# A change to a kernel

A Trainium2 kernel in raw Bass. Each change is traced through the code before it is run; then its result is given, and at the end why.

## The inputs

The reference program's inputs, by name, type and shape:

~~~text
x: float32 [2, 256, 512]
ctx_4096: float32 [2, 512, 512]
g_xattn: float32 [1]
g_ffn: float32 [1]
L0_xattn_x1_scale: float32 [1]
L0_xattn_x1_zp: float32 [1]
L0_xattn_x2_scale: float32 [1]
L0_xattn_x2_zp: float32 [1]
L0_ffn_w_gate: float32 [1376, 512]
L0_ffn_w_up: float32 [1376, 512]
L0_ffn_w_down: float32 [512, 1376]
~~~

## The kernel

This version passes the check below.

~~~python
from contextlib import ExitStack
import concourse.bass as bass
from concourse import mybir
F32 = mybir.dt.float32
BF16 = mybir.dt.bfloat16
F16 = mybir.dt.float16
I16 = mybir.dt.int16
ALU = mybir.AluOpType
ACT = mybir.ActivationFunctionType
AX_X = mybir.AxisListType.X
P = 128
F16_ZERO = 1536.0
ROUND = 1.5 * 2.0**23 + 0x6600
QMID = 128.0
LEVELS = 127.0
LN_EPS = 1e-5
CLIP = 1e-5
ROW1 = 32
def gated_layer(nc, x, ctx, w_gate_t, w_up_t, w_down_t, params, out):
    B, S, H = x.shape
    K = ctx.shape[1]
    I = w_gate_t.shape[1]
    T = B * S // P
    TB = S // P
    C = H // P
    KC = K // P
    NB = -(-I // P)
    LAST = I - (NB - 1) * P
    IP = NB * P
    G = 3
    GW = -(-I // G)
    R = 5
    LOT = 6
    group = [(j * GW, min(I, (j + 1) * GW)) for j in range(G)]
    W_COUNT = float(I * H)
    assert K == H and H == 512 and LAST % 32 == 0 and TB == 2
    WARM = [20, 0, 10, 5, 6, 6]
    down_part = [(0, 4), (4, 8), (8, NB)]
    with ExitStack() as stack:
        def sb(name, shape, dt):
            return stack.enter_context(nc.sbuf_tensor(name, shape, dt))
        def psum(name, shape, dt):
            return stack.enter_context(nc.psum_tensor(name, shape, dt))
        def sem(name):
            return stack.enter_context(nc.semaphore(name))
        prm = sb("prm", [P, 6], F32)
        gates = sb("gates", [P, 2], F32)
        inv_s = sb("inv_s", [P, 2], F32)
        mid_z = sb("mid_z", [P, 2], F32)
        neg_d = sb("neg_d", [P, 2], F32)
        k_dd = sb("k_dd", [P, 1], F32)
        c_attn = sb("c_attn", [P, 2], F32)
        xs = sb("xs", [P, T, H], F32)
        xq32 = sb("xq32", [P, T, H], F32)
        xq16 = sb("xq16", [P, T, H], BF16)
        ctx32 = sb("ctx32", [P, B, KC, H], F32)
        ctxq = sb("ctxq", [P, B, KC, H], BF16)
        p1t = sb("p1t", [P, C, T * P], BF16)
        x2t = sb("x2t", [P, C, T * P], BF16)
        rank_l = sb("rank_l", [ROW1 + 1, T * P], F32)
        rank_r = sb("rank_r", [ROW1 + 1, B, H], F32)
        wg32 = sb("wg32", [P, C, I], F32)
        wu32 = sb("wu32", [P, C, I], F32)
        wd32 = sb("wd32", [P, NB, H], F32)
        wgq = sb("wgq", [P, C, I], BF16)
        wuq = sb("wuq", [P, C, I], BF16)
        wdq = sb("wdq", [P, NB, H], BF16)
        relu_sq = sb("relu_sq", [P, T, I], F32)
        prod = sb("prod", [P, 2, IP], F32)
        prod_t = sb("prod_t", [P, 2, NB, P], BF16)
        junk_c = sb("junk_c", [P, 1], F32)
        eps_c = sb("eps_c", [P, 1], F32)
        round_c = sb("round_c", [P, 1], F32)
        id_bf = sb("id_bf", [P, P], BF16)
        id_f16 = sb("id_f16", [P, P], F16)
        ones_bf = sb("ones_bf", [P, ROW1 + 1], BF16)
        ones_32 = sb("ones_32", [P, P], F32)
        zeros = sb("zeros", [P, 512], BF16)
        stats = sb("stats", [P, 2, T, 6], F32)
        mv = sb("mv", [P, 2, T, 2], F32)
        ln = sb("ln", [P, 2, 8, T], F32)
        amax = sb("amax", [P, T], F32)
        isx = sb("isx", [P, T], F32)
        gated_f = sb("gated_f", [P, T], F32)
        gq = sb("gq", [P, 4, T], F32)
        c_out = sb("c_out", [P, T], F32)
        part = sb("part", [P, 3, C], F32)
        wmean = sb("wmean", [P, 3], F32)
        winv = sb("winv", [P, 3], F32)
        w_gu = sb("w_gu", [P, 2], F32)
        k_down = sb("k_down", [P, 1], F32)
        ring = [psum(f"ring{i}", [P, 512], F32) for i in range(R)]
        bank_t = [psum(f"bank_t{i}", [P, 1024], F16) for i in range(2)]
        bank_o = psum("bank_o", [P, 512], F32)
        row_bank = ring[T]
        def turned(t, dt):
            return bank_t[t % 2][:].bitcast(dt)[:, 0:C * P]
        prm_in = sem("prm_in")
        x_in = [sem(f"x_in{b}") for b in range(B)]
        ctx_in = [sem(f"ctx_in{i}") for i in range(2 * B)]
        w_in = [[sem(f"w{n}_in{i}") for i in range(C if n < 2 else len(down_part))] for n in range(3)]
        out_done = sem("out_done")
        consts_ready = sem("consts_ready")
        zeros_ready = sem("zeros_ready")
        pool_step = sem("pool_step")
        tanh_ready = sem("tanh_ready")
        prm_ready = sem("prm_ready")
        dve_step = sem("dve_step")
        var_ready = sem("var_ready")
        root_ready = sem("root_ready")
        norm1_ready = sem("norm1_ready")
        x_rounded = sem("x_rounded")
        x_rounded_act = sem("x_rounded_act")
        ctx_rounded_act = sem("ctx_rounded_act")
        ctx_rounded_pool = sem("ctx_rounded_pool")
        ctxq_ready = sem("ctxq_ready")
        xq_ready = sem("xq_ready")
        turned_ready = sem("turned_ready")
        p1t_ready = sem("p1t_ready")
        rows_ready = sem("rows_ready")
        rank_ready = sem("rank_ready")
        attn_ready = sem("attn_ready")
        x1_ready = sem("x1_ready")
        centred = sem("centred")
        x2_rounded = sem("x2_rounded")
        turned2_ready = sem("turned2_ready")
        x2t_ready = sem("x2t_ready")
        part_ready = sem("part_ready")
        total_ready = sem("total_ready")
        winv_ready = sem("winv_ready")
        w_rounded = [sem(f"w{n}_rounded") for n in range(3)]
        w_rounded_act = [sem(f"w{n}_rounded_act") for n in range(2)]
        wq_ready = [sem(f"w{n}q_ready") for n in range(3)]
        gate_ready = sem("gate_ready")
        relu_ready = sem("relu_ready")
        square_act = sem("square_act")
        square_dve = sem("square_dve")
        up_ready = sem("up_ready")
        prod_ready = sem("prod_ready")
        pscale_ready = sem("pscale_ready")
        prod_rounded = sem("prod_rounded")
        prod_turned = sem("prod_turned")
        prod_t_ready = sem("prod_t_ready")
        down_ready = sem("down_ready")
        out_ready = sem("out_ready")
        x_dram = x.rearrange("b (t p) h -> p b t h", p=P)
        out_dram = out.rearrange("b (t p) h -> p (b t) h", p=P)
        ctx_dram = ctx.rearrange("b (c p) n -> b p c n", p=P)
        gu_dram = [w.rearrange("(c p) i -> c p i", p=P) for w in (w_gate_t, w_up_t)]
        gu_32, gu_q = (wg32, wu32), (wgq, wuq)
        w_q16 = [w[:].bitcast(I16) for w in (wgq, wuq, wdq)]
        def piece(view, n, j):
            if n < 2:
                return view[:, :, group[j][0]:group[j][1]]
            return view[:, down_part[j][0]:down_part[j][1], :]
        def half_ctx(i):
            return i // 2, slice((i % 2) * KC // 2, (i % 2 + 1) * KC // 2)
        def blocks_of_lot(h):
            return (0, LOT) if h == 0 else (LOT, NB)
        round_on = [["dve", "act", "dve"], ["dve", "act", "dve"], ["pool", "pool", "pool"]]
        sum_on = [["act"] * 4, ["act", "act", "dve", "act"], ["act"] * 3]
        def rounded_before(n, j):
            return round_on[n][:j + 1].count(round_on[n][j])
        def round_weights(eng, n, j):
            return eng.tensor_scalar(piece(w_q16[n], n, j), piece((wg32, wu32, wd32)[n], n, j),
                                     winv[:, n:n + 1], 0.0, ALU.mult, ALU.add)
        def summed(n, i):
            if n < 2:
                return gu_32[n][:, i, :], gu_q[n][:, i, :]
            lo, hi = down_part[i]
            return wd32[:, lo:hi, :], wdq[:, lo:hi, :]
        def weights_landed(eng, n, i):
            eng.wait_ge(w_in[n][i], 32 if (n, i) == (2, len(down_part) - 1) else 16)
        block = stack.enter_context(nc.Block())
        @block.sync
        def _(sp):
            for b in range(B):
                sp.dma_start(xs[:, b * TB:(b + 1) * TB, :], x_dram[:, b]).then_inc(x_in[b], 16)
            for i in range(2 * B):
                b, rows = half_ctx(i)
                sp.dma_start(ctx32[:, b, rows, :], ctx_dram[b][:, rows, :]).then_inc(ctx_in[i], 16)
            for n in range(2):
                for c in range(C):
                    sp.dma_start(gu_32[n][:, c, :], gu_dram[n][c]).then_inc(w_in[n][c], 16)
            full = w_down_t[0:(NB - 1) * P].rearrange("(n p) h -> p n h", p=P)
            for i, (lo, hi) in enumerate(down_part):
                end = min(hi, NB - 1)
                sp.dma_start(wd32[:, lo:end, :], full[:, lo:end, :]).then_inc(w_in[2][i], 16)
            sp.dma_start(wd32[0:LAST, NB - 1, :], w_down_t[(NB - 1) * P:I, :]).then_inc(w_in[2][-1], 16)
            for t in range(T):
                sp.wait_ge(out_ready, t + 1)
                sp.dma_start(out_dram[:, t, :], xs[:, t, :]).then_inc(out_done, 16)
            sp.wait_ge(out_done, 16 * T)
        @block.gpsimd
        def _(pool):
            g = nc.gpsimd
            g.memset(eps_c[:], LN_EPS)
            g.memset(round_c[:], ROUND)
            g.memset(part[:], 0.0)
            g.memset(ones_bf[:], 1.0)
            g.memset(id_bf[:], 0.0)
            g.memset(id_f16[:], 0.0)
            g.memset(rank_l[:], 0.0)
            g.memset(rank_r[:], 0.0)
            g.memset(ones_32[:], 1.0).then_inc(pool_step, 1)
            pool.wait_ge(pool_step, 1)
            for eye in (id_bf, id_f16):
                last = g.affine_select(out=eye[:], in_=eye[:], compare_op=ALU.not_equal, fill=1.0, base=0,
                                       pattern=[[-1, P]], channel_multiplier=1)
            last.then_inc(pool_step, 1)
            pool.wait_ge(pool_step, 2)
            g.memset(rank_l[0:1, :], 1.0).then_inc(pool_step, 1)
            pool.wait_ge(pool_step, 3)
            g.memset(rank_r[ROW1:ROW1 + 1], 1.0).then_inc(pool_step, 1)
            pool.wait_ge(pool_step, 4)
            g.memset(wd32[LAST:P, NB - 1, :], 0.0).then_inc(pool_step, 1)
            pool.wait_ge(pool_step, 5)
            for i in range(2):
                last = g.memset(prod[:, i, I:IP], ROUND)
            last.then_inc(consts_ready, 1)
            pool.wait_ge(prm_ready, 1)
            for i in (1, 3):
                b, rows = half_ctx(i)
                pool.wait_ge(ctx_in[i], 16)
                g.tensor_scalar(ctxq[:, b, rows, :].bitcast(I16), ctx32[:, b, rows, :], inv_s[:, 1:2],
                                neg_d[:, 1:2], ALU.mult, ALU.add).then_inc(ctx_rounded_pool, 1)
            for j in range(len(down_part)):
                if j == 0:
                    pool.wait_ge(winv_ready, 3)
                round_weights(g, 2, j).then_inc(w_rounded[2], 1)
        @block.scalar
        def _(act):
            s = nc.scalar
            act.dma_start(prm[:], params.partition_broadcast(P)).then_inc(prm_in, 16)
            act.wait_ge(prm_in, 16)
            s.activation(gates[:], prm[:, 0:2], ACT.Tanh).then_inc(tanh_ready, 1)
            act.wait_ge(consts_ready, 1)
            s.activation(junk_c[:], eps_c[:], ACT.Sqrt)
            def sum_weights(n, i):
                weights_landed(act, n, i)
                src, dst = summed(n, i)
                s.activation(dst, src, ACT.Abs, accum_out=part[:, n, i:i + 1]).then_inc(part_ready, 1)
            def round_ctx(i):
                b, rows = half_ctx(i)
                act.wait_ge(ctx_in[i], 16)
                s.activation(ctxq[:, b, rows, :].bitcast(I16), ctx32[:, b, rows, :], ACT.Identity,
                             bias=neg_d[:, 1:2], scale=inv_s[:, 1:2]).then_inc(ctx_rounded_act, 1)
            def rank_rows(b):
                act.wait_ge(rows_ready, b + 1)
                r1 = slice(ROW1, ROW1 + 1)
                s.activation(rank_l[r1, b * S:(b + 1) * S], bank_o[r1, 0:S], ACT.Identity,
                             bias=k_dd[r1, :], scale=mid_z[r1, 1:2])
                s.activation(rank_r[0:1, b, :], row_bank[0:1, :], ACT.Identity,
                             scale=mid_z[0:1, 0:1]).then_inc(rank_ready, 1)
            def centre(b):
                act.wait_ge(var_ready, b + 2)
                sl = slice(b * TB, (b + 1) * TB)
                s.activation(ln[:, 1, 1, sl], ln[:, 1, 0, sl], ACT.Sqrt).then_inc(root_ready, 1)
                for t in range(b * TB, (b + 1) * TB):
                    s.activation(xq32[:, t, :], xs[:, t, :], ACT.Identity,
                                 bias=ln[:, 1, 2, t:t + 1]).then_inc(centred, 1)
            def gate_relu(t):
                for j, (lo, hi) in enumerate(group):
                    use = t * G + j
                    act.wait_ge(gate_ready, use + 1)
                    s.activation(relu_sq[:, t, lo:hi], ring[use % R][:, 0:hi - lo],
                                 ACT.Relu).then_inc(relu_ready, 1)
            def gate_square(t):
                act.wait_ge(relu_ready, (t + 1) * G)
                s.activation(relu_sq[:, t, :], relu_sq[:, t, :], ACT.Square).then_inc(square_act, 1)
            def round_gate_up(n, j):
                act.wait_ge(winv_ready, n + 1)
                s.activation(piece(w_q16[n], n, j), piece(gu_32[n], n, j), ACT.Copy,
                             scale=winv[:, n:n + 1]).then_inc(w_rounded_act[n], 1)
            def round_product(t):
                act.wait_ge(pscale_ready, t + 1)
                s.activation(prod[:, t % 2, 0:I], prod[:, t % 2, 0:I], ACT.Identity,
                             bias=round_c[:], scale=gq[:, 2, t:t + 1]).then_inc(prod_rounded, 1)
            def keep_product(t, h):
                act.wait_ge(prod_turned, 2 * t + h + 1)
                if h == 0 and t >= 2:
                    act.wait_ge(down_ready, t - 1)
                lo, hi = blocks_of_lot(h)
                s.activation(prod_t[:, t % 2, lo:hi, :],
                             bank_t[h][:, 0:(hi - lo) * P].rearrange("p (n q) -> p n q", q=P),
                             ACT.Copy, bias=-F16_ZERO).then_inc(prod_t_ready, 1)
            act.wait_ge(var_ready, 1)
            s.activation(ln[:, 0, 1, :], ln[:, 0, 0, :], ACT.Sqrt).then_inc(root_ready, 1)
            act.wait_ge(prm_ready, 1)
            round_ctx(0)
            act.wait_ge(norm1_ready, 1)
            for t in range(TB, T):
                s.activation(xq16[:, t, :].bitcast(I16), xs[:, t, :], ACT.Identity,
                             bias=ln[:, 0, 6, t:t + 1], scale=ln[:, 0, 5, t:t + 1]).then_inc(x_rounded_act, 1)
            round_ctx(2)
            sum_weights(0, 0)
            rank_rows(0)
            rank_rows(1)
            sum_weights(0, 1)
            centre(0)
            sum_weights(0, 2)
            centre(1)
            sum_weights(0, 3)
            round_gate_up(0, 1)
            sum_weights(1, 0)
            gate_relu(0)
            sum_weights(1, 1)
            gate_relu(1)
            sum_weights(1, 3)
            gate_relu(2)
            round_gate_up(1, 1)
            sum_weights(2, 0)
            gate_relu(3)
            gate_square(2)
            sum_weights(2, 1)
            gate_square(3)
            sum_weights(2, 2)
            for t in range(T):
                round_product(t)
                keep_product(t, 0)
                keep_product(t, 1)
        @block.vector
        def _(dve):
            v = nc.vector
            steps = [0]
            def mark(ins):
                steps[0] += 1
                ins.then_inc(dve_step, 1)
                return steps[0]
            def link(ins):
                dve.wait_ge(dve_step, mark(ins))
            def stats_of(m, t):
                return mark(v.bn_stats(stats[:, m, t, :], xs[:, t, :]))
            v.memset(zeros[:], 0.0).then_inc(zeros_ready, 1)
            dve.wait_ge(x_in[0], 16)
            for t in range(TB):
                stats_of(0, t)
            dve.wait_ge(prm_in, 16)
            v.reciprocal(inv_s[:], prm[:, 2:4])
            v.tensor_scalar(neg_d[:], prm[:, 4:6], -QMID, None, ALU.add)
            mids = mark(v.tensor_scalar(mid_z[:], prm[:, 4:6], -1.0, QMID, ALU.mult, ALU.add))
            s1s2 = mark(v.tensor_scalar(c_attn[:, 0:1], prm[:, 2:3], prm[:, 3:4], None, ALU.mult))
            dve.wait_ge(dve_step, mids)
            v.tensor_scalar(k_dd[:], mid_z[:, 0:1], mid_z[:, 1:2], float(K), ALU.mult, ALU.mult)
            dve.wait_ge(tanh_ready, 1)
            dve.wait_ge(dve_step, s1s2)
            v.tensor_tensor(c_attn[:, 1:2], c_attn[:, 0:1], gates[:, 0:1], ALU.mult).then_inc(prm_ready, 1)
            dve.wait_ge(x_in[1], 16)
            for t in range(TB, T):
                last = stats_of(0, t)
            dve.wait_ge(dve_step, last)
            for t in range(T):
                last = v.bn_aggr(mv[:, 0, t, :], stats[:, 0, t, :])
            link(last)
            def newton(m, sl, between=()):
                w = ln[:, m, :, sl]
                between = list(between)
                def step(ins):
                    n = mark(ins)
                    if between:
                        between.pop(0)()
                    dve.wait_ge(dve_step, n)
                step(v.reciprocal(w[:, 1], w[:, 1]))
                step(v.tensor_tensor(w[:, 3], w[:, 0], w[:, 1], ALU.mult))
                step(v.tensor_tensor(w[:, 3], w[:, 3], w[:, 1], ALU.mult))
                step(v.tensor_scalar(w[:, 3], w[:, 3], -0.5, 1.5, ALU.mult, ALU.add))
                step(v.tensor_tensor(w[:, 3], w[:, 3], w[:, 1], ALU.mult))
            every = slice(0, T)
            v.tensor_scalar(ln[:, 0, 0, :], mv[:, 0, :, 1], LN_EPS, None, ALU.add).then_inc(var_ready, 1)
            dve.wait_ge(root_ready, 1)
            newton(0, every)
            link(v.tensor_scalar(ln[:, 0, 5, :], ln[:, 0, 3, :], inv_s[:, 0:1], None, ALU.mult))
            link(v.tensor_tensor(ln[:, 0, 4, :], ln[:, 0, 5, :], mv[:, 0, :, 0], ALU.mult))
            v.tensor_scalar(ln[:, 0, 6, :], ln[:, 0, 4, :], -1.0, neg_d[:, 0:1], ALU.mult,
                            ALU.add).then_inc(norm1_ready, 1)
            dve.wait_ge(norm1_ready, 1)
            def round_x(t):
                v.tensor_scalar(xq16[:, t, :].bitcast(I16), xs[:, t, :], ln[:, 0, 5, t:t + 1],
                                ln[:, 0, 6, t:t + 1], ALU.mult, ALU.add).then_inc(x_rounded, 1)
            def clip_x(t):
                if t < TB:
                    dve.wait_ge(x_rounded, t + 1)
                else:
                    dve.wait_ge(x_rounded_act, t - TB + 1)
                v.tensor_scalar(xq16[:, t, :], xq16[:, t, :].bitcast(I16), -QMID, QMID - 1.0, ALU.max,
                                ALU.min).then_inc(xq_ready, 1)
            def clip_ctx(i):
                b, rows = half_ctx(i)
                dve.wait_ge((ctx_rounded_act, ctx_rounded_pool)[i % 2], i // 2 + 1)
                v.tensor_scalar(ctxq[:, b, rows, :], ctxq[:, b, rows, :].bitcast(I16), -QMID, QMID - 1.0,
                                ALU.max, ALU.min).then_inc(ctxq_ready, 1)
            def keep_p1t(t):
                dve.wait_ge(turned_ready, t + 1)
                v.tensor_copy(p1t[:, :, t * P:(t + 1) * P],
                              turned(t, BF16).rearrange("p (c q) -> p c q", q=P)).then_inc(p1t_ready, 1)
            def first_residual(t):
                dve.wait_ge(attn_ready, t + 1)
                v.scalar_tensor_tensor(out=xs[:, t, :], in0=ring[t][:], scalar=c_attn[:, 1:2],
                                       in1=xs[:, t, :], op0=ALU.mult, op1=ALU.add).then_inc(x1_ready, 1)
            def x1_stats(t):
                dve.wait_ge(x1_ready, t + 1)
                return stats_of(1, t)
            def x1_moments(b, stats_done):
                sl = slice(b * TB, (b + 1) * TB)
                dve.wait_ge(dve_step, stats_done)
                for t in range(b * TB, (b + 1) * TB):
                    last = v.bn_aggr(mv[:, 1, t, :], stats[:, 1, t, :])
                link(last)
                v.tensor_scalar(ln[:, 1, 2, sl], mv[:, 1, sl, 0], -1.0, None, ALU.mult)
                v.tensor_scalar(ln[:, 1, 0, sl], mv[:, 1, sl, 1], LN_EPS, None, ALU.add).then_inc(var_ready, 1)
            def x1_amax(t):
                dve.wait_ge(centred, t + 1)
                return mark(v.tensor_reduce(amax[:, t:t + 1], xq32[:, t, :], AX_X, ALU.max,
                                            apply_absolute_value=True))
            def x1_scales(b):
                sl = slice(b * TB, (b + 1) * TB)
                w = ln[:, 1, :, sl]
                link(v.tensor_tensor(w[:, 4], amax[:, sl], w[:, 3], ALU.mult))
                link(v.tensor_scalar(w[:, 4], w[:, 4], CLIP, None, ALU.max))
                link(v.reciprocal(w[:, 5], w[:, 4]))
                link(v.scalar_tensor_tensor(out=w[:, 6], in0=w[:, 5], scalar=LEVELS, in1=w[:, 3],
                                            op0=ALU.mult, op1=ALU.mult))
                v.tensor_scalar(isx[:, sl], w[:, 4], 1.0 / LEVELS, None, ALU.mult)
                for t in range(b * TB, (b + 1) * TB):
                    v.tensor_scalar(xq32[:, t, :], xq32[:, t, :], ln[:, 1, 6, t:t + 1], ROUND, ALU.mult,
                                    ALU.add).then_inc(x2_rounded, 1)
            def keep_x2t(t):
                dve.wait_ge(turned2_ready, t + 1)
                v.tensor_scalar(x2t[:, :, t * P:(t + 1) * P],
                                turned(t, F16).rearrange("p (c q) -> p c q", q=P), -F16_ZERO, None,
                                ALU.add).then_inc(x2t_ready, 1)
            def sum_weights(n, i):
                weights_landed(dve, n, i)
                v.tensor_reduce(part[:, n, i:i + 1], summed(n, i)[0],
                                AX_X, ALU.add, apply_absolute_value=True).then_inc(part_ready, 1)
            def weight_scale(n):
                dve.wait_ge(total_ready, n + 1)
                one = slice(n, n + 1)
                link(v.reduce_sum(wmean[:, one], bank_o[:, n * C:(n + 1) * C], AX_X))
                link(v.tensor_scalar(wmean[:, one], wmean[:, one], 1.0 / W_COUNT, CLIP, ALU.mult, ALU.max))
                v.reciprocal(winv[:, one], wmean[:, one]).then_inc(winv_ready, 1)
                dve.wait_ge(winv_ready, n + 1)
            def round_piece(n, j):
                round_weights(v, n, j).then_inc(w_rounded[n], 1)
            def clip_piece(n, j):
                dve.wait_ge(w_rounded_act[n] if round_on[n][j] == "act" else w_rounded[n], rounded_before(n, j))
                v.tensor_scalar(piece((wgq, wuq, wdq)[n], n, j), piece(w_q16[n], n, j), -1.0, 1.0, ALU.max,
                                ALU.min).then_inc(wq_ready[n], 1)
            def quantise_gate_up(n):
                round_piece(n, 0)
                clip_piece(n, 0)
                round_piece(n, 2)
                clip_piece(n, 1)
                clip_piece(n, 2)
            def gate_square(t):
                dve.wait_ge(relu_ready, (t + 1) * G)
                v.tensor_tensor(relu_sq[:, t, :], relu_sq[:, t, :], relu_sq[:, t, :],
                                ALU.mult).then_inc(square_dve, 1)
            for t in range(TB):
                round_x(t)
            for t in range(TB):
                clip_x(t)
            clip_ctx(0)
            for t in range(TB):
                keep_p1t(t)
            clip_ctx(1)
            for t in range(TB, T):
                clip_x(t)
            for t in range(TB, T):
                keep_p1t(t)
            clip_ctx(2)
            clip_ctx(3)
            for t in range(TB):
                first_residual(t)
            for t in range(TB):
                last = x1_stats(t)
            x1_moments(0, last)
            for t in range(TB, T):
                first_residual(t)
            dve.wait_ge(root_ready, 2)
            last = []
            newton(1, slice(0, TB), [lambda: last.append(x1_stats(2)), lambda: last.append(x1_stats(3)),
                                     lambda: x1_amax(0), lambda: last.append(x1_amax(1))])
            dve.wait_ge(dve_step, last[-1])
            x1_moments(1, last[1])
            x1_scales(0)
            for t in range(TB):
                keep_x2t(t)
            dve.wait_ge(root_ready, 3)
            newton(1, slice(TB, T), [lambda: x1_amax(2), lambda: last.append(x1_amax(3))])
            dve.wait_ge(dve_step, last[-1])
            x1_scales(1)
            for t in range(TB, T):
                keep_x2t(t)
            weight_scale(0)
            quantise_gate_up(0)
            sum_weights(1, 2)
            gate_square(0)
            weight_scale(1)
            quantise_gate_up(1)
            gate_square(1)
            link(v.tensor_scalar(w_gu[:, 0:1], wmean[:, 0:1], wmean[:, 0:1], wmean[:, 1:2], ALU.mult, ALU.mult))
            link(v.tensor_tensor(gated_f[:], isx[:], isx[:], ALU.mult))
            link(v.scalar_tensor_tensor(out=gated_f[:], in0=gated_f[:], scalar=w_gu[:, 0:1], in1=isx[:],
                                        op0=ALU.mult, op1=ALU.mult))
            def gated_product(t, j):
                lo, hi = group[j]
                use = t * G + j
                dve.wait_ge(up_ready, use + 1)
                if j == 0:
                    dve.wait_ge(square_dve if t < TB else square_act, t % TB + 1)
                    if t >= 2:
                        dve.wait_ge(prod_turned, 2 * (t - 1))
                v.tensor_tensor(prod[:, t % 2, lo:hi], ring[(T * G + use) % R][:, 0:hi - lo],
                                relu_sq[:, t, lo:hi], ALU.mult).then_inc(prod_ready, 1)
            def product_amax(t):
                dve.wait_ge(prod_ready, (t + 1) * G)
                return mark(v.tensor_reduce(gq[:, 0, t:t + 1], prod[:, t % 2, 0:I], AX_X, ALU.max,
                                            apply_absolute_value=True))
            def product_scale(t, between):
                one = slice(t, t + 1)
                n = mark(v.tensor_scalar(gq[:, 0, one], gq[:, 0, one], gated_f[:, one], CLIP, ALU.mult, ALU.max))
                between[0]()
                dve.wait_ge(dve_step, n)
                n = mark(v.reciprocal(gq[:, 1, one], gq[:, 0, one]))
                between[1]()
                dve.wait_ge(dve_step, n)
                v.tensor_scalar(gq[:, 2, one], gq[:, 1, one], gated_f[:, one], LEVELS, ALU.mult,
                                ALU.mult).then_inc(pscale_ready, 1)
            def down_factor(t):
                return mark(v.tensor_scalar(c_out[:, t:t + 1], gq[:, 0, t:t + 1], k_down[:, 0:1], None, ALU.mult))
            def second_residual(t):
                dve.wait_ge(down_ready, t + 1)
                v.scalar_tensor_tensor(out=xs[:, t, :], in0=bank_o[:], scalar=c_out[:, t:t + 1],
                                       in1=xs[:, t, :], op0=ALU.mult, op1=ALU.add).then_inc(out_ready, 1)
            def nothing():
                pass
            for j in range(G):
                gated_product(0, j)
            dve.wait_ge(dve_step, product_amax(0))
            product_scale(0, [lambda: gated_product(1, 0), lambda: gated_product(1, 1)])
            gated_product(1, 2)
            dve.wait_ge(dve_step, product_amax(1))
            product_scale(1, [lambda: gated_product(2, 0), lambda: gated_product(2, 1)])
            weight_scale(2)
            gated_product(2, 2)
            k_done = mark(v.tensor_scalar(k_down[:], wmean[:, 2:3], gates[:, 1:2], 1.0 / LEVELS, ALU.mult,
                                          ALU.mult))
            dve.wait_ge(dve_step, k_done)
            factor = [down_factor(0), down_factor(1)]
            clip_piece(2, 0)
            clip_piece(2, 1)
            dve.wait_ge(dve_step, product_amax(2))
            product_scale(2, [lambda: clip_piece(2, 2), nothing])
            factor.append(down_factor(2))
            for j in range(G):
                gated_product(3, j)
            dve.wait_ge(dve_step, factor[-1])
            second_residual(0)
            dve.wait_ge(dve_step, product_amax(3))
            product_scale(3, [nothing, nothing])
            second_residual(1)
            dve.wait_ge(dve_step, down_factor(3))
            second_residual(2)
            second_residual(3)
        @block.tensor
        def _(pe):
            m = nc.tensor
            def turn_x(t):
                pe.wait_ge(xq_ready, t + 1)
                if t >= 2:
                    pe.wait_ge(p1t_ready, t - 1)
                o = turned(t, BF16)
                for c in range(C):
                    last = m.transpose(o[:, c * P:(c + 1) * P], xq16[:, t, c * P:(c + 1) * P], id_bf[:])
                last.then_inc(turned_ready, 1)
            def turn_x1(t):
                pe.wait_ge(x2_rounded, t + 1)
                if t >= 2:
                    pe.wait_ge(x2t_ready, t - 1)
                o = turned(t, F16)
                low = xq32[:, t, :].bitcast(F16).rearrange("p (h two) -> p h two", two=2)
                for c in range(C):
                    last = m.transpose(o[:, c * P:(c + 1) * P], low[:, c * P:(c + 1) * P, 0], id_f16[:])
                last.then_inc(turned2_ready, 1)
            def row_sums(b):
                for c in range(C):
                    m.matmul(bank_o[0:ROW1 + 1, 0:S], ones_bf[:], p1t[:, c, b * S:(b + 1) * S],
                             start=(c == 0), stop=(c == C - 1))
                for c in range(KC):
                    last = m.matmul(row_bank[0:ROW1 + 1, :], ones_bf[:], ctxq[:, b, c, :],
                                    start=(c == 0), stop=(c == KC - 1))
                last.then_inc(rows_ready, 1)
            def attend(t):
                b = t // TB
                tok = slice(t * P, (t + 1) * P)
                pe.wait_ge(p1t_ready, t + 1)
                for c in range(KC):
                    if t % TB == 0 and c % 2 == 0:
                        pe.wait_ge(ctxq_ready, 2 * b + c // 2 + 1)
                    m.matmul(ring[t][:], p1t[:, c, tok], ctxq[:, b, c, :], start=(c == 0), stop=False)
            def attend_rank(t):
                pe.wait_ge(rank_ready, t // TB + 1)
                m.matmul(ring[t][:], rank_l[:, t * P:(t + 1) * P], rank_r[:, t // TB, :], start=False,
                         stop=True).then_inc(attn_ready, 1)
            def weight_total(n):
                pe.wait_ge(part_ready, (C, 2 * C, 2 * C + len(down_part))[n])
                m.matmul(bank_o[:, n * C:(n + 1) * C], ones_32[:], part[:, n, :], start=True,
                         stop=True).then_inc(total_ready, 1)
            def project(n, t):
                if n == 0:
                    pe.wait_ge(x2t_ready, t + 1)
                for j, (lo, hi) in enumerate(group):
                    use = (n * T + t) * G + j
                    if use < R:
                        pe.wait_ge(x1_ready, min(use + 1, T))
                    elif use - R < T * G:
                        pe.wait_ge(relu_ready, use - R + 1)
                    else:
                        pe.wait_ge(prod_ready, use - R - T * G + 1)
                    if t == 0:
                        pe.wait_ge(wq_ready[n], j + 1)
                    for c in range(C):
                        last = m.matmul(ring[use % R][:, 0:hi - lo], x2t[:, c, t * P:(t + 1) * P],
                                        gu_q[n][:, c, lo:hi], start=(c == 0), stop=(c == C - 1))
                    last.then_inc((gate_ready, up_ready)[n], 1)
            def turn_product(t):
                pe.wait_ge(prod_rounded, t + 1)
                low = prod[:, t % 2, :].bitcast(F16).rearrange("p (i two) -> p i two", two=2)
                for h in range(2):
                    if t >= 1:
                        pe.wait_ge(prod_t_ready, 2 * (t - 1) + h + 1)
                    lo, hi = blocks_of_lot(h)
                    for i in range(lo, hi):
                        last = m.transpose(bank_t[h][:, (i - lo) * P:(i - lo + 1) * P],
                                           low[:, i * P:(i + 1) * P, 0], id_f16[:])
                    last.then_inc(prod_turned, 1)
            def down(t):
                if t >= 1:
                    pe.wait_ge(out_ready, t)
                for i in range(NB):
                    if t == 0 and i in [lo for lo, _ in down_part]:
                        pe.wait_ge(wq_ready[2], [lo for lo, _ in down_part].index(i) + 1)
                    if i in (0, LOT):
                        pe.wait_ge(prod_t_ready, 2 * t + 1 + (i == LOT))
                    last = m.matmul(bank_o[:], prod_t[:, t % 2, i, :], wdq[:, i, :], start=(i == 0),
                                    stop=(i == NB - 1))
                last.then_inc(down_ready, 1)
            def keep_warm(bank, n):
                for _ in range(n):
                    m.matmul(bank[:], zeros[:, 0:P], zeros[:], start=True, stop=True)
            pe.wait_ge(zeros_ready, 1)
            keep_warm(ring[0], WARM[0])
            pe.wait_ge(consts_ready, 1)
            for t in range(TB):
                turn_x(t)
            keep_warm(ring[0], WARM[1])
            for t in range(TB, T):
                turn_x(t)
            for b in range(B):
                for t in range(b * TB, (b + 1) * TB):
                    attend(t)
                row_sums(b)
                for t in range(b * TB, (b + 1) * TB):
                    attend_rank(t)
            keep_warm(row_bank, WARM[2])
            for t in range(TB):
                turn_x1(t)
            keep_warm(row_bank, WARM[3])
            for t in range(TB, T):
                turn_x1(t)
            pe.wait_ge(x2t_ready, T)
            weight_total(0)
            keep_warm(row_bank, WARM[4])
            for t in range(T):
                project(0, t)
            weight_total(1)
            keep_warm(bank_t[0][:].bitcast(F32), WARM[5])
            project(1, 0)
            project(1, 1)
            weight_total(2)
            project(1, 2)
            turn_product(0)
            project(1, 3)
            down(0)
            for t in range(1, T):
                turn_product(t)
                down(t)
def kernel(x, ctx_4096, g_xattn, g_ffn, L0_xattn_x1_scale, L0_xattn_x1_zp, L0_xattn_x2_scale,
           L0_xattn_x2_zp, L0_ffn_w_gate, L0_ffn_w_up, L0_ffn_w_down):
    import numpy as np
    import concourse.bacc as bacc
    from concourse.bass_utils import run_bass_kernel_spmd
    scalars = [g_xattn, g_ffn, L0_xattn_x1_scale, L0_xattn_x2_scale, L0_xattn_x1_zp, L0_xattn_x2_zp]
    arrays = {
        "x": np.ascontiguousarray(x),
        "ctx": np.ascontiguousarray(ctx_4096),
        "w_gate_t": np.ascontiguousarray(np.asarray(L0_ffn_w_gate).T),
        "w_up_t": np.ascontiguousarray(np.asarray(L0_ffn_w_up).T),
        "w_down_t": np.ascontiguousarray(np.asarray(L0_ffn_w_down).T),
        "params": np.concatenate([np.asarray(a).reshape(1) for a in scalars]),
    }
    nc = bacc.Bacc("TRN2", target_bir_lowering=False, num_devices=1)
    args = [nc.dram_tensor(name, a.shape, mybir.dt.from_np(a.dtype), kind="ExternalInput").ap()
            for name, a in arrays.items()]
    out = nc.dram_tensor("out", arrays["x"].shape, F32, kind="ExternalOutput").ap()
    gated_layer(nc, *args, out)
    return run_bass_kernel_spmd(nc, [arrays], core_ids=[0]).results[0]["out"]
~~~

## The check

Each version is built for the chip and then run in the instruction-level simulator with its race detector on. The run must end, and the outputs must be finite and agree with the reference within bounds. A version can fail by a data race, a semaphore race, a deadlock, NaN or inf, wrong values, a read of memory that it has not written, or a refusal by the build. The simulator fills memory that was never written with NaN and refuses most reads of bytes that still belong to an earlier tile.

## Change 1, to the kernel above

~~~diff
--- before.py
+++ after.py
@@ -15,7 +15,6 @@
 LEVELS = 127.0
 LN_EPS = 1e-5
 CLIP = 1e-5
-ROW1 = 32
 def gated_layer(nc, x, ctx, w_gate_t, w_up_t, w_down_t, params, out):
     B, S, H = x.shape
     K = ctx.shape[1]
@@ -34,7 +33,7 @@
     group = [(j * GW, min(I, (j + 1) * GW)) for j in range(G)]
     W_COUNT = float(I * H)
     assert K == H and H == 512 and LAST % 32 == 0 and TB == 2
-    WARM = [20, 0, 10, 5, 6, 6]
+    WARM = [34, 4, 8, 5, 6, 4]
     down_part = [(0, 4), (4, 8), (8, NB)]
     with ExitStack() as stack:
         def sb(name, shape, dt):
@@ -48,8 +47,10 @@
         inv_s = sb("inv_s", [P, 2], F32)
         mid_z = sb("mid_z", [P, 2], F32)
         neg_d = sb("neg_d", [P, 2], F32)
-        k_dd = sb("k_dd", [P, 1], F32)
         c_attn = sb("c_attn", [P, 2], F32)
+        c_mid = sb("c_mid", [P, 2], F32)
+        c_kdd = sb("c_kdd", [P, 1], F32)
+        tok_rest = sb("tok_rest", [P, T], F32)
         xs = sb("xs", [P, T, H], F32)
         xq32 = sb("xq32", [P, T, H], F32)
         xq16 = sb("xq16", [P, T, H], BF16)
@@ -57,8 +58,6 @@
         ctxq = sb("ctxq", [P, B, KC, H], BF16)
         p1t = sb("p1t", [P, C, T * P], BF16)
         x2t = sb("x2t", [P, C, T * P], BF16)
-        rank_l = sb("rank_l", [ROW1 + 1, T * P], F32)
-        rank_r = sb("rank_r", [ROW1 + 1, B, H], F32)
         wg32 = sb("wg32", [P, C, I], F32)
         wu32 = sb("wu32", [P, C, I], F32)
         wd32 = sb("wd32", [P, NB, H], F32)
@@ -73,7 +72,7 @@
         round_c = sb("round_c", [P, 1], F32)
         id_bf = sb("id_bf", [P, P], BF16)
         id_f16 = sb("id_f16", [P, P], F16)
-        ones_bf = sb("ones_bf", [P, ROW1 + 1], BF16)
+        ones_bf = sb("ones_bf", [P, P], BF16)
         ones_32 = sb("ones_32", [P, P], F32)
         zeros = sb("zeros", [P, 512], BF16)
         stats = sb("stats", [P, 2, T, 6], F32)
@@ -92,7 +91,7 @@
         ring = [psum(f"ring{i}", [P, 512], F32) for i in range(R)]
         bank_t = [psum(f"bank_t{i}", [P, 1024], F16) for i in range(2)]
         bank_o = psum("bank_o", [P, 512], F32)
-        row_bank = ring[T]
+        col_bank = [bank_o, ring[T]]
         def turned(t, dt):
             return bank_t[t % 2][:].bitcast(dt)[:, 0:C * P]
         prm_in = sem("prm_in")
@@ -117,8 +116,11 @@
         xq_ready = sem("xq_ready")
         turned_ready = sem("turned_ready")
         p1t_ready = sem("p1t_ready")
-        rows_ready = sem("rows_ready")
-        rank_ready = sem("rank_ready")
+        col_sums = sem("col_sums")
+        row_sums = sem("row_sums")
+        tok_rest_ready = sem("tok_rest_ready")
+        rest_ready = sem("rest_ready")
+        x_rest_ready = sem("x_rest_ready")
         attn_ready = sem("attn_ready")
         x1_ready = sem("x1_ready")
         centred = sem("centred")
@@ -200,8 +202,6 @@
             g.memset(ones_bf[:], 1.0)
             g.memset(id_bf[:], 0.0)
             g.memset(id_f16[:], 0.0)
-            g.memset(rank_l[:], 0.0)
-            g.memset(rank_r[:], 0.0)
             g.memset(ones_32[:], 1.0).then_inc(pool_step, 1)
             pool.wait_ge(pool_step, 1)
             for eye in (id_bf, id_f16):
@@ -209,12 +209,8 @@
                                        pattern=[[-1, P]], channel_multiplier=1)
             last.then_inc(pool_step, 1)
             pool.wait_ge(pool_step, 2)
-            g.memset(rank_l[0:1, :], 1.0).then_inc(pool_step, 1)
+            g.memset(wd32[LAST:P, NB - 1, :], 0.0).then_inc(pool_step, 1)
             pool.wait_ge(pool_step, 3)
-            g.memset(rank_r[ROW1:ROW1 + 1], 1.0).then_inc(pool_step, 1)
-            pool.wait_ge(pool_step, 4)
-            g.memset(wd32[LAST:P, NB - 1, :], 0.0).then_inc(pool_step, 1)
-            pool.wait_ge(pool_step, 5)
             for i in range(2):
                 last = g.memset(prod[:, i, I:IP], ROUND)
             last.then_inc(consts_ready, 1)
@@ -224,6 +220,9 @@
                 pool.wait_ge(ctx_in[i], 16)
                 g.tensor_scalar(ctxq[:, b, rows, :].bitcast(I16), ctx32[:, b, rows, :], inv_s[:, 1:2],
                                 neg_d[:, 1:2], ALU.mult, ALU.add).then_inc(ctx_rounded_pool, 1)
+            for t in range(T):
+                pool.wait_ge(rest_ready, t + 1)
+                g.tensor_tensor(xs[:, t, :], xs[:, t, :], xq32[:, t, :], ALU.add).then_inc(x_rest_ready, 1)
             for j in range(len(down_part)):
                 if j == 0:
                     pool.wait_ge(winv_ready, 3)
@@ -245,13 +244,11 @@
                 act.wait_ge(ctx_in[i], 16)
                 s.activation(ctxq[:, b, rows, :].bitcast(I16), ctx32[:, b, rows, :], ACT.Identity,
                              bias=neg_d[:, 1:2], scale=inv_s[:, 1:2]).then_inc(ctx_rounded_act, 1)
-            def rank_rows(b):
-                act.wait_ge(rows_ready, b + 1)
-                r1 = slice(ROW1, ROW1 + 1)
-                s.activation(rank_l[r1, b * S:(b + 1) * S], bank_o[r1, 0:S], ACT.Identity,
-                             bias=k_dd[r1, :], scale=mid_z[r1, 1:2])
-                s.activation(rank_r[0:1, b, :], row_bank[0:1, :], ACT.Identity,
-                             scale=mid_z[0:1, 0:1]).then_inc(rank_ready, 1)
+            def zero_point_rest(t):
+                act.wait_ge(col_sums, t // TB + 1)
+                act.wait_ge(tok_rest_ready, 1)
+                s.activation(xq32[:, t, :], col_bank[t // TB][:], ACT.Identity, bias=tok_rest[:, t:t + 1],
+                             scale=c_mid[:, 0:1]).then_inc(rest_ready, 1)
             def centre(b):
                 act.wait_ge(var_ready, b + 2)
                 sl = slice(b * TB, (b + 1) * TB)
@@ -294,8 +291,8 @@
                              bias=ln[:, 0, 6, t:t + 1], scale=ln[:, 0, 5, t:t + 1]).then_inc(x_rounded_act, 1)
             round_ctx(2)
             sum_weights(0, 0)
-            rank_rows(0)
-            rank_rows(1)
+            for t in range(T):
+                zero_point_rest(t)
             sum_weights(0, 1)
             centre(0)
             sum_weights(0, 2)
@@ -341,13 +338,17 @@
             mids = mark(v.tensor_scalar(mid_z[:], prm[:, 4:6], -1.0, QMID, ALU.mult, ALU.add))
             s1s2 = mark(v.tensor_scalar(c_attn[:, 0:1], prm[:, 2:3], prm[:, 3:4], None, ALU.mult))
             dve.wait_ge(dve_step, mids)
-            v.tensor_scalar(k_dd[:], mid_z[:, 0:1], mid_z[:, 1:2], float(K), ALU.mult, ALU.mult)
+            v.tensor_scalar(c_kdd[:], mid_z[:, 0:1], mid_z[:, 1:2], float(K), ALU.mult,
+                            ALU.mult).then_inc(prm_ready, 1)
             dve.wait_ge(tanh_ready, 1)
             dve.wait_ge(dve_step, s1s2)
-            v.tensor_tensor(c_attn[:, 1:2], c_attn[:, 0:1], gates[:, 0:1], ALU.mult).then_inc(prm_ready, 1)
+            c_done = mark(v.tensor_tensor(c_attn[:, 1:2], c_attn[:, 0:1], gates[:, 0:1], ALU.mult))
             dve.wait_ge(x_in[1], 16)
             for t in range(TB, T):
                 last = stats_of(0, t)
+            dve.wait_ge(dve_step, c_done)
+            v.tensor_scalar(c_mid[:], mid_z[:], c_attn[:, 1:2], None, ALU.mult)
+            v.tensor_tensor(c_kdd[:], c_kdd[:], c_attn[:, 1:2], ALU.mult)
             dve.wait_ge(dve_step, last)
             for t in range(T):
                 last = v.bn_aggr(mv[:, 0, t, :], stats[:, 0, t, :])
@@ -395,6 +396,7 @@
                               turned(t, BF16).rearrange("p (c q) -> p c q", q=P)).then_inc(p1t_ready, 1)
             def first_residual(t):
                 dve.wait_ge(attn_ready, t + 1)
+                dve.wait_ge(x_rest_ready, t + 1)
                 v.scalar_tensor_tensor(out=xs[:, t, :], in0=ring[t][:], scalar=c_attn[:, 1:2],
                                        in1=xs[:, t, :], op0=ALU.mult, op1=ALU.add).then_inc(x1_ready, 1)
             def x1_stats(t):
@@ -470,6 +472,9 @@
                 keep_p1t(t)
             clip_ctx(2)
             clip_ctx(3)
+            dve.wait_ge(row_sums, 1)
+            v.tensor_scalar(tok_rest[:], bank_t[0][:].bitcast(F32)[:, 0:T], c_mid[:, 1:2], c_kdd[:], ALU.mult,
+                            ALU.add).then_inc(tok_rest_ready, 1)
             for t in range(TB):
                 first_residual(t)
             for t in range(TB):
@@ -542,23 +547,21 @@
             gated_product(1, 2)
             dve.wait_ge(dve_step, product_amax(1))
             product_scale(1, [lambda: gated_product(2, 0), lambda: gated_product(2, 1)])
+            gated_product(2, 2)
+            dve.wait_ge(dve_step, product_amax(2))
+            product_scale(2, [lambda: gated_product(3, 0), lambda: gated_product(3, 1)])
+            gated_product(3, 2)
             weight_scale(2)
-            gated_product(2, 2)
             k_done = mark(v.tensor_scalar(k_down[:], wmean[:, 2:3], gates[:, 1:2], 1.0 / LEVELS, ALU.mult,
                                           ALU.mult))
-            dve.wait_ge(dve_step, k_done)
-            factor = [down_factor(0), down_factor(1)]
             clip_piece(2, 0)
             clip_piece(2, 1)
-            dve.wait_ge(dve_step, product_amax(2))
-            product_scale(2, [lambda: clip_piece(2, 2), nothing])
-            factor.append(down_factor(2))
-            for j in range(G):
-                gated_product(3, j)
-            dve.wait_ge(dve_step, factor[-1])
-            second_residual(0)
+            clip_piece(2, 2)
+            dve.wait_ge(dve_step, k_done)
+            for t in range(T - 1):
+                last = down_factor(t)
             dve.wait_ge(dve_step, product_amax(3))
-            product_scale(3, [nothing, nothing])
+            product_scale(3, [lambda: second_residual(0), nothing])
             second_residual(1)
             dve.wait_ge(dve_step, down_factor(3))
             second_residual(2)
@@ -583,26 +586,26 @@
                 for c in range(C):
                     last = m.transpose(o[:, c * P:(c + 1) * P], low[:, c * P:(c + 1) * P, 0], id_f16[:])
                 last.then_inc(turned2_ready, 1)
-            def row_sums(b):
-                for c in range(C):
-                    m.matmul(bank_o[0:ROW1 + 1, 0:S], ones_bf[:], p1t[:, c, b * S:(b + 1) * S],
-                             start=(c == 0), stop=(c == C - 1))
+            def sum_columns(b):
                 for c in range(KC):
-                    last = m.matmul(row_bank[0:ROW1 + 1, :], ones_bf[:], ctxq[:, b, c, :],
-                                    start=(c == 0), stop=(c == KC - 1))
-                last.then_inc(rows_ready, 1)
+                    if c % 2 == 0:
+                        pe.wait_ge(ctxq_ready, 2 * b + c // 2 + 1)
+                    last = m.matmul(col_bank[b][:], ones_bf[:], ctxq[:, b, c, :], start=(c == 0),
+                                    stop=(c == KC - 1))
+                last.then_inc(col_sums, 1)
+            def sum_rows():
+                pe.wait_ge(p1t_ready, T)
+                for t in range(T):
+                    for c in range(C):
+                        last = m.matmul(bank_t[0][:].bitcast(F32)[:, t:t + 1], p1t[:, c, t * P:(t + 1) * P],
+                                        ones_bf[:, 0:1], start=(c == 0), stop=(c == C - 1))
+                last.then_inc(row_sums, 1)
             def attend(t):
-                b = t // TB
-                tok = slice(t * P, (t + 1) * P)
                 pe.wait_ge(p1t_ready, t + 1)
                 for c in range(KC):
-                    if t % TB == 0 and c % 2 == 0:
-                        pe.wait_ge(ctxq_ready, 2 * b + c // 2 + 1)
-                    m.matmul(ring[t][:], p1t[:, c, tok], ctxq[:, b, c, :], start=(c == 0), stop=False)
-            def attend_rank(t):
-                pe.wait_ge(rank_ready, t // TB + 1)
-                m.matmul(ring[t][:], rank_l[:, t * P:(t + 1) * P], rank_r[:, t // TB, :], start=False,
-                         stop=True).then_inc(attn_ready, 1)
+                    last = m.matmul(ring[t][:], p1t[:, c, t * P:(t + 1) * P], ctxq[:, t // TB, c, :],
+                                    start=(c == 0), stop=(c == KC - 1))
+                last.then_inc(attn_ready, 1)
             def weight_total(n):
                 pe.wait_ge(part_ready, (C, 2 * C, 2 * C + len(down_part))[n])
                 m.matmul(bank_o[:, n * C:(n + 1) * C], ones_32[:], part[:, n, :], start=True,
@@ -657,31 +660,33 @@
             keep_warm(ring[0], WARM[1])
             for t in range(TB, T):
                 turn_x(t)
-            for b in range(B):
-                for t in range(b * TB, (b + 1) * TB):
-                    attend(t)
-                row_sums(b)
-                for t in range(b * TB, (b + 1) * TB):
-                    attend_rank(t)
-            keep_warm(row_bank, WARM[2])
+            sum_columns(0)
+            attend(0)
+            sum_rows()
+            attend(1)
+            sum_columns(1)
+            attend(2)
+            attend(3)
+            pe.wait_ge(rest_ready, T)
+            keep_warm(ring[T], WARM[2])
             for t in range(TB):
                 turn_x1(t)
-            keep_warm(row_bank, WARM[3])
+            keep_warm(ring[T], WARM[3])
             for t in range(TB, T):
                 turn_x1(t)
             pe.wait_ge(x2t_ready, T)
             weight_total(0)
-            keep_warm(row_bank, WARM[4])
+            keep_warm(ring[T], WARM[4])
             for t in range(T):
                 project(0, t)
             weight_total(1)
             keep_warm(bank_t[0][:].bitcast(F32), WARM[5])
             project(1, 0)
             project(1, 1)
-            weight_total(2)
             project(1, 2)
             turn_product(0)
             project(1, 3)
+            weight_total(2)
             down(0)
             for t in range(1, T):
                 turn_product(t)
~~~

### Trace

1. Hunks in order.
 - `ROW1` is dropped; `WARM` becomes `[34, 4, 8, 5, 6, 4]`.
 - `k_dd`, `rank_l`, `rank_r` go; `c_mid`, `c_kdd`, `tok_rest` come; `ones_bf` widens to [P, P].
 - `row_bank` becomes `col_bank = [bank_o, ring[T]]`.
 - `rows_ready`, `rank_ready` become `col_sums`, `row_sums`, `tok_rest_ready`, `rest_ready`, `x_rest_ready`.
 - Pool: three `pool_step` stages remain; a new loop adds `xq32` into `xs`.
 - Activation: `rank_rows` becomes `zero_point_rest(t)`, PSUM to `xq32`.
 - Vector: `prm_ready` moves to the `c_kdd` write; `c_mid` and a scaled `c_kdd` are added; `first_residual` gains a wait; `tok_rest` is computed from `bank_t[0]`; the tail is reordered, with `gated_product(3, j)` ahead of `weight_scale(2)`.
 - Tensor: `sum_columns`, `sum_rows`; `attend` closes its own group; `weight_total(2)` moves to just before `down(0)`.

2. Removed setup. `pool_step` now goes 1 (ones_32), 2 (second affine_select), 3 (wd32 tail), with waits at 1, 2, 3. No reader of `rank_l` or `rank_r` remains. `ones_bf` is filled before `consts_ready`, which the tensor queue awaits. The counts agree.

3. `prm_ready`. Its waiters use `inv_s` and `neg_d`, issued on the vector queue before `mids`; the `c_kdd` write follows `dve.wait_ge(dve_step, mids)`. Does the early signal expose `c_attn`? The waiters on Pool and Activation do not read it. `c_mid` and the second `c_kdd` write come after `dve.wait_ge(dve_step, c_done)`, and `c_done` is the step on `c_attn[:, 1:2]`, issued after the first `c_kdd` write. Later `link` waits separate them from `tok_rest`. Closed.

4. Algebra. The old correction was c·(d1·colsum + d2·rowsum + K·d1·d2). Now `c_mid` is (d1·c, d2·c) and `c_kdd` is K·d1·d2·c. `tok_rest` is rowsum·`c_mid[:, 1:2]` + `c_kdd`, and `zero_point_rest` adds colsum·`c_mid[:, 0:1]`. With an all-ones [128, 128] stationary operand, each row of the `col_bank` output holds the column sums. The values match.

5. `sum_rows`. The output is `bank_t[0]` viewed as fp32, columns 0 to 3, four groups one after another. Does a later `start` spoil an earlier column? The Trainium skill's PSUM page says that first_mm clears bits, not data, and each group is finished before the next opens. Prior readers `keep_p1t(0)` and `keep_p1t(2)` are covered by `pe.wait_ge(p1t_ready, T)`. The next writer, `turn_x1(0)`, waits `x2_rounded` 1, raised by the vector queue long after `tok_rest`. Closed.

6. `col_bank`. `sum_columns(0)` waits `ctxq_ready` 1 and 2, `sum_columns(1)` waits 3 and 4; `attend(0)` and `attend(1)` follow the first and `attend(2)` and `attend(3)` the second, so the dropped waits are covered. Activation reads `bank_o` for t = 0, 1 and `ring[4]` for t = 2, 3 after `col_sums` 1 and 2. Could the tensor queue overwrite them early? `pe.wait_ge(rest_ready, T)` stands before `keep_warm(ring[T], WARM[2])` and before `weight_total(0)`. Closed.

7. `xs` and `xq32`. Pool waits `rest_ready` t+1, reads `xq32[:, t, :]` and updates `xs` in SBUF, legal for it. Earlier `xs` readers on the vector queue precede `tok_rest`, and those on Activation precede `zero_point_rest`. `first_residual(t)` waits `x_rest_ready` t+1. `centre(0)` rewrites `xq32` only after `var_ready` 2, which follows `first_residual(0)` and `(1)`; `centre(1)` needs `var_ready` 3, after `first_residual(3)`. No open overlap.

8. Does the attention stage cycle? The vector queue waits `row_sums` 1 after `clip_ctx(3)`; `sum_rows` needs `p1t_ready` 4 and `ctxq_ready` 2, both raised earlier on the vector queue. Activation's `zero_point_rest(2)` needs `col_sums` 2, and the tensor queue reaches `sum_columns(1)` without waiting on any `zero_point_rest`. It advances.

9. Feed-forward up to product 2. `gated_product(0, *)` and `(1, *)` have no `prod_turned` wait. `gated_product(2, 0)` waits `prod_turned` ≥ 2·(2−1) = 2, given by `turn_product(0)`. The tensor queue reaches that after `project(1, 2)`, whose uses 18 to 20 wait `prod_ready` 2 to 4, i.e. up to `gated_product(1, 0)`. `turn_product(0)` waits `prod_rounded` 1, after `product_scale(0, ...)`. `project(1, 3)`, uses 21 to 23, waits `prod_ready` 5 to 7; the seventh is `gated_product(2, 0)`, which has its 2. All advance.

10. Product 3. The vector queue now runs `product_scale(2, [lambda: gated_product(3, 0), ...])`, then `gated_product(3, 2)`, then `weight_scale(2)`, then the three `clip_piece(2, ...)`. In `gated_product(3, 0)`, j == 0 and t >= 2, so `dve.wait_ge(prod_turned, 2 * (t - 1))` is a wait for 4. Each `turn_product` increments `prod_turned` twice, so 4 needs `turn_product(1)`.

11. Who reaches `turn_product(1)`? The tensor queue's tail is `turn_product(0)`, `project(1, 3)`, `weight_total(2)`, `down(0)`, then the loop with t = 1. In `down(0)`, i = 0 is the first entry of `down_part`, so it waits `wq_ready[2]` ≥ 1. The only increment of that semaphore is `clip_piece(2, j)` on the vector queue, after `gated_product(3, 0)`.

12. Could another path supply it? `clip_piece(2, 0)` also needs Pool's rounding, which waits `winv_ready` 3 from `weight_scale(2)`, equally behind the blocked wait. No other engine raises `prod_turned` or `wq_ready[2]`. When both queues stop, `prod_turned` is 2 against 4 and `wq_ready[2]` is 0 against 1. The old order put `clip_piece(2, 0)` and `(2, 1)` before `gated_product(3, j)`, and `(2, 2)` inside `product_scale(2, ...)`, so `down(0)` could finish first.

13. Remaining tail. `weight_total(2)` itself needs only `part_ready` 11, with eight from gate and up and three from Activation's last sums. Its `bank_o` write precedes `down(0)`. `down_factor(0..2)` use `k_down` after `k_done`, and `second_residual(0)` inside `product_scale(3, ...)` follows the wait on `product_amax(3)`, which is later than those factors. Nothing earlier than step 11 fails.

14. Weighing: the new attention path closes at `rest_ready`, `x_rest_ready` and `p1t_ready`. The reordered tail makes the vector queue wait for `turn_product(1)` while the tensor queue waits in `down(0)` for a clip that stands behind that wait. Both queues are in order, so the cycle holds on every schedule. The forecast is a deadlock.

Verdict before the run: it deadlocks (chance of passing: 2 in 100).

### Result

The version deadlocked.

~~~text
DeadlockException: Deadlock detected!
simulate(): machine quiescent with 23 timeline(s) still parked — deadlock:
  core 0 I-114: parked on SemWait { wait: SyncWait { sync_type: semaphore, id: 149, ant_name: Some("winv_ready"), wait_mode: sem_ge_imm, wait_value: Some(3), wait_reg: None }, receive_overhead_ns: 35 }
  core 0 I-215: parked on SemWait { wait: SyncWait { sync_type: semaphore, id: 166, ant_name: Some("prod_turned"), wait_mode: sem_ge_imm, wait_value: Some(3), wait_reg: None }, receive_overhead_ns: 8 }
  core 0 I-487: parked on SemWait { wait: SyncWait { sync_type: semaphore, id: 166, ant_name: Some("prod_turned"), wait_mode: sem_ge_imm, wait_value: Some(4), wait_reg: None }, receive_overhead_ns: 7 }
[cut]
~~~

## Trying a fix

Steps 10 to 12 found it. I-487, `prod_turned` 4, is `gated_product(3, 0)`; I-215, `prod_turned` 3, is `keep_product(1, 0)`; I-114, `winv_ready` 3, is Pool. The tensor wait is cut away. `turn_product(1)` must precede `down(0)`, which keeps the new vector order.

~~~diff
--- before.py
+++ after.py
@@ -688,8 +688,10 @@
             project(1, 3)
             weight_total(2)
+            turn_product(1)
             down(0)
-            for t in range(1, T):
+            for t in range(2, T):
                 turn_product(t)
-                down(t)
+                down(t - 1)
+            down(T - 1)
 def kernel(x, ctx_4096, g_xattn, g_ffn, L0_xattn_x1_scale, L0_xattn_x1_zp, L0_xattn_x2_scale,
            L0_xattn_x2_zp, L0_ffn_w_gate, L0_ffn_w_up, L0_ffn_w_down):
~~~

`turn_product(1)` needs only `prod_rounded` 2 and `prod_t_ready` 1 and 2, all reachable before product 3. Its increments reach 4, so `weight_scale(2)` and the clips follow. Each later turn still waits for its banks to be copied out, and `keep_product(2, 0)` and `(3, 0)` wait for `down_ready` 1 and 2, issued before their turns. `second_residual(0)` needs only `down(0)`. The remaining risk is a hidden race in the new attention path. Chance of passing: 88 in 100.

The patched version passed the check.

The run confirms the cure in the simulator; the patched version was not run on a chip. Only the order of turns and down projections on the tensor queue changes, with no added wait and no hunk of the change given up. The forecast's "`second_residual(0)` needs only `down(0)`" is too narrow: it also reads `c_out[:, 0:1]`, which `down_factor(0)` writes after `k_done`. Putting `weight_scale(2)` and the clips back ahead of `gated_product(3, j)` on the vector queue would also break the cycle, but it would give up that hunk of the change; it was not run.

## Why change 1 failed

The deciding rule is in the code: two in-order queues each wait for an increment that stands behind the other's wait. In the original kernel `clip_piece(2, 0)`, which raises `wq_ready[2]`, stood ahead of `gated_product(3, j)`, so `down(0)` could start. The Trainium skill's hang-debugging page names unsatisfiable semaphore waits as a cause of kernel hangs, so a chip would hang too; not run.

The trace in hindsight. The forecast of the trace was right; steps 10 to 12 decided it, and they hold. Recounted: uses 18 to 20 wait `prod_ready` 2 to 4, uses 21 to 23 wait 5 to 7, and `part_ready` 11 is 4 + 4 + 3. The result supports step 9, that the program advances to this point. The patched version passed with the attention path unchanged, which agrees with steps 3 to 8, where no fault was found. No second fault showed.

To carry over. When work is reordered on one in-order queue, take each wait that moved earlier, find the instruction that raises its semaphore to that value, and check that neither that instruction nor anything before it on its own queue waits, directly or through other queues, for work now behind the moved wait.
